# A change to a kernel

A Trainium2 kernel in Tile. Each change is traced through the code before it is run; then its result is given, and at the end why.

## The inputs

From the reference program:

~~~python
kernel_name = 'mk_decoder_preln_d2_seqx_r4_bdb4b0'
~~~

The reference program's inputs, by name, type and shape:

~~~text
x: float32 [32, 128, 256]
ctx_1024: float32 [32, 128, 256]
L0_attn_Wq: float32 [256, 256]
L0_attn_bq: float32 [256]
L0_attn_Wk: float32 [256, 256]
L0_attn_bk: float32 [256]
L0_attn_Wv: float32 [256, 256]
L0_attn_bv: float32 [256]
L0_xattn_W_Q: float32 [16, 256, 16]
L0_xattn_W_K: float32 [16, 256, 16]
L0_xattn_W_V: float32 [16, 256, 16]
L0_xattn_g_w: float32 [256, 256]
L0_xattn_g_b: float32 [256]
L0_xattn_out_w: float32 [256, 256]
L0_xattn_out_b: float32 [256]
L0_ffn_Wg: float32 [256, 8]
L0_ffn_W1: float32 [8, 256, 512]
L0_ffn_W2: float32 [8, 256, 512]
L0_ffn_W3: float32 [8, 512, 256]
L1_attn_omega_proj_w: float32 [2016, 256]
L1_attn_omega_proj_b: float32 [2016]
L1_attn_omega_out_w: float32 [256, 64]
L1_attn_omega_out_b: float32 [256]
L1_attn_vq_proj_in_w: float32 [64, 256]
L1_attn_vq_proj_in_b: float32 [64]
L1_attn_vq_proj_out_w: float32 [256, 64]
L1_attn_vq_proj_out_b: float32 [256]
L1_attn_codebook: float32 [64, 64]
L1_attn_omega_mix: float32 []
L1_attn_vq_mix: float32 []
L1_attn_norm_w: float32 [256]
L1_xattn_Wq: float32 [256, 256]
L1_xattn_bq: float32 [256]
L1_xattn_Wk: float32 [256, 16]
L1_xattn_bk: float32 [16]
L1_xattn_Wv: float32 [256, 16]
L1_xattn_bv: float32 [16]
L1_ffn_routing_W: float32 [8, 256]
L1_ffn_expert_bias: float32 [8]
L1_ffn_sW1: float32 [256, 128]
L1_ffn_sb1: float32 [128]
L1_ffn_sW2: float32 [128, 256]
L1_ffn_sb2: float32 [256]
L1_ffn_rW1: float32 [8, 256, 128]
L1_ffn_rb1: float32 [8, 128]
L1_ffn_rW2: float32 [8, 128, 256]
L1_ffn_rb2: float32 [8, 256]
~~~

## The kernel

This version passes the check below. Parts that the changes do not touch are left out, as marked.

~~~python
from contextlib import ExitStack
import concourse.bass as bass
from concourse import mybir
from concourse._compat import with_exitstack
from concourse.masks import make_identity
F32 = mybir.dt.float32
AF = mybir.ActivationFunctionType
ALU = mybir.AluOpType
AX = mybir.AxisListType
P = 128
B = 32
D = 256
NC = D // P
GB = 4
NG = B // GB
GT = GB * P
H = 16
HD = 16
E = 8
FF0 = 512
NF0 = FF0 // P
OM = 64
LN_EPS = 1e-5
GN_EPS = 1e-5
RMS_EPS = 1e-6
NORM_EPS = 1e-12
ROWS = dict(
    A_bq=(0, 256), B_gb=(256, 256), B_ob=(512, 256), E_bv=(768, 16), E_bq=(784, 256),
    F_eb=(1040, 8), F_sb2=(1048, 256), D_vib=(1304, 64), D_vob=(1368, 256),
)
N_ROWS = 1624
COLS = dict(A_bk=(0, 2), A_bv=(2, 2), E_bk=(4, 1), F_rb1=(5, 8), F_sb1=(13, 1))
N_COLS = 14
WB = dict(q=(0, 256), k=(256, 256), v=(512, 272), kr=(784, 128), g=(912, 256), o=(1168, 256))
N_WB = 1424
class K:
    def __init__(self, ctx, tc, ins, out):
        self.ctx, self.tc, self.nc, self.ins, self.out = ctx, tc, tc.nc, ins, out
        nc = self.nc
        self.const = const = ctx.enter_context(tc.tile_pool(name="const", bufs=1))
        self.ps = ctx.enter_context(
            tc.tile_pool(name="ps", bufs=4, space=bass.MemoryType.PSUM)
        )
        self.lnp = ctx.enter_context(tc.tile_pool(name="ln", bufs=2))
        self.n = 0
        self.x = [const.tile([P, GB, D], F32, name=f"x{g}", tag=f"x{g}") for g in range(NG)]
        self.load_x(0)
        self.rows = self.load("rows", [1, N_ROWS])
        self.cols = self.load("cols", [P, N_COLS])
        self.ident = const.tile([P, P], F32, name="ident", tag="ident")
        make_identity(nc, self.ident)
        self.ones = const.tile([1, P], F32, name="ones", tag="ones")
        nc.vector.memset(self.ones, 1.0)
        self.mhalf = const.tile([P, GB * H], F32, name="mhalf", tag="mhalf")
        nc.vector.memset(self.mhalf, -0.5)
        self.half = const.tile([P, GB * E], F32, name="half", tag="half")
        nc.vector.memset(self.half, 0.5)
        self.kp = [
            const.tile([P, GT], F32, name=f"kp{g}", tag=f"kp{g}") for g in range(NG)
        ]
        self.vp = [
            const.tile([P, GB, HD + 1], F32, name=f"vp{g}", tag=f"vp{g}") for g in range(NG)
        ]
        for t in self.vp:
            nc.gpsimd.memset(t[:, :, HD : HD + 1], 1.0)
    def load(self, name, shape):
        t = self.const.tile(shape, F32, name=f"w_{name}", tag=f"w_{name}")
        self.nc.sync.dma_start(out=t, in_=self.ins[name])
        return t
    def load_x(self, g):
        src = self.ins["x"].rearrange("b p d -> p b d")
        self.nc.sync.dma_start(out=self.x[g], in_=src[:, g * GB : (g + 1) * GB, :])
    def load_rest(self):
        for g in range(1, NG):
            self.load_x(g)
        self.wB = self.load("wB", [P, NC, N_WB])
        self.wg0 = self.load("wg0", [P, NC, E])
        self.tri = self.load("tri", [P, E, E])
        self.wE = self.load("wE", [P, NC, D])
        self.wr1 = self.load("wr1", [P, NC, E])
        self.rw1 = self.load("rw1", [P, E, NC, P])
        self.rw2 = self.load("rw2", [P, E, D])
        self.sw1 = self.load("sw1", [P, NC, P])
        self.sw2 = self.load("sw2", [P, D])
        self.rb2 = self.load("rb2", [E, D])
    def row(self, name):
        o, n = ROWS[name]
        return self.rows[0:1, o : o + n]
    def col(self, name, i=0):
        o = COLS[name][0] + i
        return self.cols[:, o : o + 1]
    def wb(self, name, c):
        o, n = WB[name]
        return self.wB[:, c, o : o + n]
    def bank(self, shape, tag="m"):
        self.n += 1
        return self.ps.tile(shape, F32, name=f"ps{self.n}", tag=tag)
    def rsqrt(self, out, in_, n):
        self.nc.gpsimd.tensor_tensor(out, in_, self.mhalf[: in_.shape[0], 0:n], ALU.pow)
    def bias_mm(self, out, name, m=P, stop=True):
        self.nc.tensor.matmul(out, lhsT=self.ones[0:1, 0:m], rhs=self.row(name), start=False, stop=stop)
    def project(self, out, xT, w, i, bias=None):
        for c in range(NC):
            self.nc.tensor.matmul(
                out, lhsT=xT[:, c, i * P : (i + 1) * P], rhs=w(c),
                start=c == 0, stop=c == NC - 1 and bias is None,
            )
        if bias is not None:
            self.bias_mm(out, bias)
    def layernorm(self, g, pool=None, name="h"):
        nc = self.nc
        x = self.x[g]
        st = self.lnp.tile([P, GB, 6], F32, name="ln_st")
        mv = self.lnp.tile([P, GB, 2], F32, name="ln_mv")
        ve = self.lnp.tile([P, GB], F32, name="ln_ve")
        rs = self.lnp.tile([P, GB], F32, name="ln_rs")
        h = (pool or self.lnp).tile([P, GB, D], F32, name=name)
        for i in range(GB):
            nc.vector.bn_stats(st[:, i, :], x[:, i, :])
            nc.vector.bn_aggr(mv[:, i, :], st[:, i, :])
        nc.vector.tensor_scalar_add(ve, mv[:, :, 1], LN_EPS)
        self.rsqrt(rs, ve, GB)
        for i in range(GB):
            nc.vector.tensor_scalar(
                h[:, i, :], x[:, i, :], mv[:, i, 0:1], rs[:, i : i + 1], ALU.subtract, ALU.mult
            )
        return h
    def transposed(self, out, h):
        nc = self.nc
        for c in range(NC):
            pt = self.bank([P, GB, P])
            for i in range(GB):
                nc.tensor.transpose(pt[:, i, :], h[:, i, c * P : (c + 1) * P], self.ident)
            to = out[:, c, :].rearrange("p (i t) -> p i t", i=GB)
            if c == 0:
                nc.scalar.copy(to, pt)
            else:
                nc.vector.tensor_copy(to, pt)
        return out
    def ranks(self, pool, v):
        nc = self.nc
        by_e = v.unsqueeze(3).to_broadcast([P, GB, E, E])
        by_j = v.unsqueeze(2).to_broadcast([P, GB, E, E])
        gt = pool.tile([P, GB, E, E], F32, name="rk_gt")
        eq = pool.tile([P, GB, E, E], F32, name="rk_eq")
        rank = pool.tile([P, GB, E], F32, name="rk")
        nc.vector.tensor_tensor(gt, by_j, by_e, ALU.is_gt)
        nc.vector.tensor_tensor(eq, by_j, by_e, ALU.is_equal)
        nc.vector.tensor_mul(eq, eq, self.tri.unsqueeze(1).to_broadcast([P, GB, E, E]))
        nc.vector.tensor_add(gt, gt, eq)
        nc.vector.tensor_reduce(rank, gt, AX.X, ALU.add)
        return rank
def stage_a(k):
    nc, tc = k.nc, k.tc
    with (
        tc.tile_pool(name="a1", bufs=1) as p1,
        tc.tile_pool(name="a2", bufs=2) as p2,
    ):
        wA = p1.tile([P, NC, 3 * D], F32, name="a_w")
        nc.scalar.dma_start(out=wA, in_=k.ins["wA"])
        k.load_rest()
        for g in range(NG):
            h = k.layernorm(g)
            hT = k.transposed(p2.tile([P, NC, GT], F32, name="a_hT"), h)
            soft = {}
            for what, w0 in (("k", D), ("v", 2 * D)):
                e = p2.tile([P, NC, GB, P], F32, name=f"a_e{what}")
                rs = p2.tile([P, NC, GB], F32, name=f"a_rs{what}")
                mx = p2.tile([P, NC, GB], F32, name=f"a_mx{what}")
                sm = p2.tile([P, NC, GB], F32, name=f"a_sm{what}")
# ... lines 171 to 189 left out
            eq = p2.tile([P, GB, D], F32, name="a_eq")
            mq = p2.tile([P, GB], F32, name="a_mq")
            sq = p2.tile([P, GB], F32, name="a_sq")
            rq = p2.tile([P, GB], F32, name="a_rq")
# ... lines 194 to 205 left out
            qT = p2.tile([P, NC, GB, P], F32, name="a_qT")
            for c in range(NC):
# ... lines 208 to 213 left out
                nc.gpsimd.tensor_tensor(
                    ev[:, c], ev[:, c], rv[:, c, :].unsqueeze(2).to_broadcast([P, GB, P]), ALU.mult
                )
            v = p2.tile([P, GB, D], F32, name="a_v")
            for i2 in range(GB // 2):
                pt = k.bank([P, 2, D])
                for u in range(2):
                    for c in range(NC):
                        nc.tensor.transpose(
                            pt[:, u, c * P : (c + 1) * P], ev[:, c, 2 * i2 + u, :], k.ident
                        )
                nc.scalar.copy(v[:, 2 * i2 : 2 * i2 + 2, :], pt)
            pa = k.bank([P, GB, P])
            for i in range(GB):
# ... lines 228 to 232 left out
            at = p2.tile([P, GB, P], F32, name="a_at")
            nc.scalar.copy(at, pa)
            for i2 in range(GB // 2):
                po = k.bank([P, 2, D])
                for u in range(2):
                    i = 2 * i2 + u
                    nc.tensor.matmul(po[:, u, :], lhsT=at[:, i, :], rhs=v[:, i, :], start=True, stop=True)
                for u in range(2):
                    i = 2 * i2 + u
                    nc.vector.scalar_tensor_tensor(
                        k.x[g][:, i, :], po[:, u, :], rq[:, i : i + 1], k.x[g][:, i, :],
                        ALU.mult, ALU.add,
                    )
def stage_b(k):
    nc, tc = k.nc, k.tc
    with (
        tc.tile_pool(name="b1", bufs=1) as p1,
        tc.tile_pool(name="b2", bufs=2) as p2,
    ):
        trig = p1.tile([P, 2, 2 * D], F32, name="b_trig")
        nc.sync.dma_start(out=trig, in_=k.ins["trig"])
        decay = p1.tile([P, 4, 4, P], F32, name="b_decay")
        nc.sync.dma_start(out=decay, in_=k.ins["decay"])
        cos, sin = trig[:, 0, :], trig[:, 1, :]
        sin2 = sin.rearrange("p (m two) -> p m two", two=2)
        pads = []
        for i in range(2):
            t = p1.tile([P, 2 * H, 2 * HD], F32, name=f"b_pad{i}")
            nc.gpsimd.memset(t, 0.0)
            pads.append(t)
        src = k.ins["ctx"].rearrange("b p d -> p b d")
        for g in range(NG):
            cg = p2.tile([P, GB, D], F32, name="b_c")
            nc.sync.dma_start(out=cg, in_=src[:, g * GB : (g + 1) * GB, :])
            cT = k.transposed(p2.tile([P, NC, GT], F32, name="b_cT"), cg)
            h = k.layernorm(g)
            hT = k.transposed(p2.tile([P, NC, GT], F32, name="b_hT"), h)
            pk = k.bank([P, GT])
            for c in range(NC):
                nc.tensor.matmul(pk, lhsT=k.wb("kr", c), rhs=cT[:, c, :], start=c == 0, stop=c == NC - 1)
            nc.scalar.activation(k.kp[g], pk, AF.Identity, bias=k.col("E_bk"))
            cen = p2.tile([P, GB, H, HD], F32, name="b_cen")
            gate = p2.tile([P, GB, D], F32, name="b_gate")
            for i in range(GB):
                pqk = k.bank([P, 2 * D])
                k.project(pqk[:, 0:D], hT, lambda c: k.wb("q", c), i)
                k.project(pqk[:, D : 2 * D], cT, lambda c: k.wb("k", c), i)
                pv = k.bank([P, D + HD])
                for c in range(NC):
                    nc.tensor.matmul(
                        pv, lhsT=cT[:, c, i * P : (i + 1) * P], rhs=k.wb("v", c), start=c == 0, stop=False
                    )
                k.bias_mm(pv[:, D : D + HD], "E_bv")
                v = p2.tile([P, D], F32, name="b_v")
                nc.scalar.copy(v, pv[:, 0:D])
                nc.scalar.copy(k.vp[g][:, i, 0:HD], pv[:, D : D + HD])
                ra = p2.tile([P, 2 * D], F32, name="b_ra")
                rb = p2.tile([P, 2 * D], F32, name="b_rb")
# ... lines 291 to 303 left out
                qkT = p2.tile([P, 2, 4, P], F32, name="b_qkT")
# ... lines 305 to 311 left out
                sim = p2.tile([P, 4, 4, P], F32, name="b_sim")
                for r in range(4):
                    rows = slice(32 * r, 32 * r + HD)
                    psim = k.bank([P, 4, P], "s")
                    for j in range(4):
# ... lines 317 to 319 left out
                        )
                    nc.vector.tensor_mul(sim[:, r], psim, decay[:, r])
                pr = k.bank([P, H, HD])
                for hh in range(H):
                    nc.tensor.matmul(
                        pr[:, hh, :], lhsT=sim[:, hh % 4, hh // 4, :], rhs=v[:, hh * HD : (hh + 1) * HD],
                        start=True, stop=True,
                    )
                mu = p2.tile([P, H], F32, name="b_mu")
                nc.vector.tensor_reduce(mu, pr, AX.X, ALU.add)
                nc.vector.tensor_scalar_mul(mu, mu, 1.0 / HD)
                nc.vector.tensor_sub(cen[:, i], pr, mu.unsqueeze(2).to_broadcast([P, H, HD]))
                pg = k.bank([P, D])
                k.project(pg, hT, lambda c: k.wb("g", c), i, "B_gb")
                nc.scalar.activation(gate[:, i, :], pg, AF.Silu)
            cen3 = cen.rearrange("p i h d -> p (i h) d")
            sq = p1.tile([P, GB * H, HD], F32, name="b_sq")
            nc.gpsimd.tensor_tensor(sq, cen3, cen3, ALU.mult)
            var = p2.tile([P, GB * H], F32, name="b_var")
            nc.vector.tensor_reduce(var, sq, AX.X, ALU.add)
            nc.vector.tensor_scalar(var, var, 1.0 / HD, GN_EPS, ALU.mult, ALU.add)
            rs = p2.tile([P, GB * H], F32, name="b_rs")
            k.rsqrt(rs, var, GB * H)
            nc.vector.tensor_mul(cen3, cen3, rs.unsqueeze(2).to_broadcast([P, GB * H, HD]))
            nc.gpsimd.tensor_tensor(gate, gate, cen.rearrange("p i h d -> p i (h d)"), ALU.mult)
            rT = k.transposed(p2.tile([P, NC, GT], F32, name="b_rT"), gate)
            for i2 in range(GB // 2):
                po = k.bank([P, 2, D])
                for u in range(2):
                    k.project(po[:, u, :], rT, lambda c: k.wb("o", c), 2 * i2 + u, "B_ob")
                xs = k.x[g][:, 2 * i2 : 2 * i2 + 2, :]
                nc.vector.tensor_add(xs, po, xs)
def stage_c(k):
    nc, tc = k.nc, k.tc
    with (
        tc.tile_pool(name="c1", bufs=1) as p1,
        tc.tile_pool(name="cw", bufs=2) as pw,
        tc.tile_pool(name="c2", bufs=2) as p2,
        tc.tile_pool(name="c3", bufs=3) as p3,
    ):
        hTs, ws = [], []
        for g in range(NG):
            h = k.layernorm(g)
            hT = k.transposed(p1.tile([P, NC, GT], F32, name=f"c_hT{g}"), h)
            hTs.append(hT)
            pl = k.bank([P, GB, E])
            for i in range(GB):
                k.project(pl[:, i, :], hT, lambda c: k.wg0[:, c, :], i)
            lg = p2.tile([P, GB, E], F32, name="c_lg")
            nc.vector.tensor_copy(lg, pl)
            rank = k.ranks(p2, lg)
            sel, top = [], []
            for n in range(2):
                s = p2.tile([P, GB, E], F32, name=f"c_sel{n}")
                nc.vector.tensor_single_scalar(s, rank, float(n), ALU.is_equal)
                m = p2.tile([P, GB, E], F32, name=f"c_m{n}")
                nc.vector.tensor_mul(m, s, lg)
                t = p2.tile([P, GB], F32, name=f"c_top{n}")
                nc.vector.tensor_reduce(t, m, AX.X, ALU.add)
                sel.append(s)
                top.append(t)
            ex = p2.tile([P, GB], F32, name="c_ex")
            nc.vector.tensor_sub(ex, top[1], top[0])
            nc.scalar.activation(ex, ex, AF.Exp)
            p = p2.tile([P, GB], F32, name="c_p")
            nc.vector.tensor_scalar_add(p, ex, 1.0)
            nc.vector.reciprocal(p, p)
            q = p2.tile([P, GB], F32, name="c_q")
            nc.vector.tensor_mul(q, ex, p)
            w = p1.tile([P, GB, E], F32, name=f"c_w{g}")
            nc.vector.tensor_mul(w, sel[0], p.unsqueeze(2).to_broadcast([P, GB, E]))
            nc.vector.tensor_mul(sel[1], sel[1], q.unsqueeze(2).to_broadcast([P, GB, E]))
            nc.vector.tensor_add(w, w, sel[1])
            ws.append(w)
        for e in range(E):
            w12 = pw.tile([P, 2, NC, FF0], F32, name="c_w12")
            nc.sync.dma_start(out=w12, in_=k.ins["w12"][e])
            w3 = pw.tile([P, NF0, D], F32, name="c_w3")
            nc.scalar.dma_start(out=w3, in_=k.ins["w3"][e])
            for g in range(NG):
                hid = p2.tile([P, NF0, GT], F32, name="c_hid")
                for f in range(NF0):
                    pu = [k.bank([P, GT], "s") for _ in range(2)]
                    for n in range(2):
                        for c in range(NC):
                            nc.tensor.matmul(
                                pu[n], lhsT=w12[:, n, c, f * P : (f + 1) * P], rhs=hTs[g][:, c, :],
                                start=c == 0, stop=c == NC - 1,
                            )
                    su = p3.tile([P, GT], F32, name="c_su")
                    nc.scalar.activation(su, pu[0], AF.Silu)
                    nc.vector.tensor_mul(hid[:, f, :], pu[1], su)
                for i2 in range(GB // 2):
                    py = k.bank([P, 2, D])
                    for u in range(2):
                        i = 2 * i2 + u
                        for f in range(NF0):
                            nc.tensor.matmul(
                                py[:, u, :], lhsT=hid[:, f, i * P : (i + 1) * P], rhs=w3[:, f, :],
                                start=f == 0, stop=f == NF0 - 1,
                            )
                    for u in range(2):
                        i = 2 * i2 + u
                        xs = k.x[g][:, i, :]
                        nc.vector.scalar_tensor_tensor(
                            xs, py[:, u, :], ws[g][:, i, e : e + 1], xs, ALU.mult, ALU.add
                        )
def stage_d(k):
    nc, tc = k.nc, k.tc
    NE = OM * OM
    with (
        tc.tile_pool(name="d1", bufs=1) as p1,
        ExitStack() as late,
    ):
        names = dict(vin=[P, NC, OM], vout=[OM, D], code=[OM, OM], wout=[OM, D], mix=[P, 2], normw=[P, D],
                     ob=[OM, D], oba=[OM, 2, OM], iota=[B, OM])
        w = {}
        for name, shape in names.items():
            w[name] = p1.tile(shape, F32, name=f"d_{name}")
            nc.scalar.dma_start(out=w[name], in_=k.ins[name])
        mean = p1.tile([P, 1], F32, name="d_mean")
        nc.vector.memset(mean, 1.0 / P)
        hm = p1.tile([P, NC, B], F32, name="d_hm")
        hmn = p1.tile([P, NC, B], F32, name="d_hmn")
        om = p1.tile([OM, B, OM], F32, name="d_om")
        ys = []
        with tc.tile_pool(name="dw", bufs=1) as pw:
            wu = pw.tile([P, NC, OM, OM], F32, name="d_wu")
            for c in range(NC):
                nc.sync.dma_start(out=wu[:, c], in_=k.ins["wu"][:, c])
            phm = k.bank([P, NC, B])
            for g in range(NG):
                y = k.layernorm(g, p1, f"d_y{g}")
                ys.append(y)
                for i in range(GB):
                    for c in range(NC):
                        b = g * GB + i
                        nc.tensor.matmul(
                            phm[:, c, b : b + 1], lhsT=y[:, i, c * P : (c + 1) * P], rhs=mean,
                            start=True, stop=True,
                        )
            nc.vector.tensor_copy(hm, phm)
            nc.vector.tensor_scalar_mul(hmn, hm, -1.0)
            ba = p1.tile([OM, OM], F32, name="d_ba")
            nc.vector.tensor_sub(ba, w["oba"][:, 0, :], w["oba"][:, 1, :])
            NJ = 512 // B
# ... lines 466 to 482 left out
        p2 = late.enter_context(tc.tile_pool(name="d2", bufs=2))
        G = p1.tile([OM, B, OM], F32, name="d_G")
        NB = 8
        for b8 in range(B // NB):
# ... lines 487 to 491 left out
            m2 = p2.tile([OM, NB, OM], F32, name="d_m2")
# ... lines 493 to 504 left out
        def normalized(v, n, name):
            sq = p1.tile([n, OM], F32, name=f"d_sq{name}")
            ss = p1.tile([n, 1], F32, name=f"d_ss{name}")
            nc.scalar.activation(sq, v, AF.Square, accum_out=ss)
            nc.gpsimd.tensor_tensor(ss, ss, k.half[0:n, 0:1], ALU.pow)
            nc.vector.tensor_scalar_max(ss, ss, NORM_EPS)
            nc.vector.reciprocal(ss, ss)
            vn = p1.tile([n, OM], F32, name=f"d_vn{name}")
            nc.vector.tensor_scalar_mul(vn, v, ss)
            return vn
        def flipped(v, n, name):
            pt = k.bank([OM, n])
            nc.tensor.transpose(pt, v, k.ident[0:n, 0:n])
            t = p1.tile([OM, n], F32, name=f"d_t{name}")
            nc.vector.tensor_copy(t, pt)
            return t
# ... lines 521 to 524 left out
        vi = p1.tile([B, OM], F32, name="d_vi")
# ... lines 526 to 530 left out
        sc = p1.tile([B, OM], F32, name="d_sc")
        nc.vector.tensor_copy(sc, psc)
        best = p1.tile([B, 1], F32, name="d_best")
        nc.vector.tensor_reduce(best, sc, AX.X, ALU.max)
        nc.vector.tensor_scalar(sc, sc, best, -float(OM), ALU.is_equal, ALU.mult)
        nc.vector.tensor_add(sc, sc, w["iota"])
# ... lines 537 to 541 left out
        vo = p1.tile([B, OM], F32, name="d_vo")
# ... lines 543 to 548 left out
        add = p1.tile([OM, D], F32, name="d_add")
# ... lines 550 to 555 left out
        for g in range(NG):
# ... lines 557 to 560 left out
            xh = p2.tile([OM, GB, P], F32, name="d_xh")
# ... lines 562 to 565 left out
            xr = p2.tile([OM, GB, P], F32, name="d_xr")
            nc.scalar.copy(xr, px)
            pick = p2.tile([OM, GB, P], F32, name="d_pick")
# ... lines 569 to 571 left out
            o = p2.tile([P, GB, D], F32, name="d_o")
            ss = p2.tile([P, GB], F32, name="d_ss")
            rs = p2.tile([P, GB], F32, name="d_rs")
            for i2 in range(GB // 2):
# ... lines 576 to 582 left out
                for u in range(2):
                    i = 2 * i2 + u
                    sq = p2.tile([P, D], F32, name="d_sqo")
# ... lines 586 to 593 left out
def stage_e(k):
    nc, tc = k.nc, k.tc
    with (
        tc.tile_pool(name="e1", bufs=1) as p1,
        tc.tile_pool(name="e2", bufs=2) as p2,
    ):
        pads = []
        for i in range(2):
            t = p1.tile([P, H, 2 * HD], F32, name=f"e_pad{i}")
            nc.gpsimd.memset(t, 0.0)
            pads.append(t)
        for g in range(NG):
            h = k.layernorm(g)
            hT = k.transposed(p2.tile([P, NC, GT], F32, name="e_hT"), h)
            for i in range(GB):
# ... lines 609 to 614 left out
                def turned(name):
                    pt = k.bank([P, 4, P])
                    for j in range(4):
                        nc.tensor.transpose(pt[:, j, :], flat[:, j * P : (j + 1) * P], k.ident)
                    t = p2.tile([P, 4, P], F32, name=name)
                    nc.scalar.copy(t, pt)
                    return t
# ... lines 622 to 632 left out
                e = p2.tile([P, H, P], F32, name="e_e")
# ... lines 634 to 645 left out
                rc = p2.tile([P, H], F32, name="e_rc")
                nc.vector.reciprocal(rc, po[:, :, HD])
                t = p2.tile([P, H, HD], F32, name="e_t")
# ... lines 649 to 651 left out
def stage_f(k):
    nc, tc = k.nc, k.tc
    with (
        tc.tile_pool(name="f1", bufs=1) as p1,
        tc.tile_pool(name="f2", bufs=2) as p2,
        tc.tile_pool(name="f3", bufs=3) as p3,
    ):
        hTs, cfs = [], []
        for g in range(NG):
            h = k.layernorm(g)
            hT = k.transposed(p1.tile([P, NC, GT], F32, name=f"f_hT{g}"), h)
# ... lines 663 to 666 left out
            lg = p2.tile([P, GB, E], F32, name="f_lg")
            nc.vector.tensor_copy(lg, pl)
            ex = p2.tile([P, GB, E], F32, name="f_ex")
            nc.vector.scalar_tensor_tensor(ex, lg, -1.0, lg, ALU.mult, ALU.min)
            nc.scalar.activation(ex, ex, AF.Exp)
            z = p2.tile([P, GB, E], F32, name="f_z")
# ... lines 673 to 675 left out
            z2 = p2.tile([P, GB, E], F32, name="f_z2")
            nc.vector.tensor_mul(z2, z, z)
            s = p2.tile([P, GB, E], F32, name="f_s")
# ... lines 679 to 684 left out
            act = p2.tile([P, GB, E], F32, name="f_act")
# ... lines 686 to 689 left out
            cf = p1.tile([P, GB, E], F32, name=f"f_cf{g}")
            nc.vector.scalar_tensor_tensor(cf, rank, 2.0, act, ALU.is_lt, ALU.mult)
            cfs.append(cf)
        for g in range(NG):
            def hidden(w, bias):
                ph = k.bank([P, GT], "s")
                for c in range(NC):
                    nc.tensor.matmul(ph, lhsT=w(c), rhs=hTs[g][:, c, :], start=c == 0, stop=c == NC - 1)
                hid = p3.tile([P, GT], F32, name="f_hid")
                nc.scalar.activation(hid, ph, AF.Silu, bias=bias)
                return hid
# ... lines 701 to 704 left out
            cfT = p2.tile([E, GB, P], F32, name="f_cfT")
# ... lines 706 to 717 left out
            for e in range(E):
                hid = hidden(lambda c: k.rw1[:, e, c, :], k.col("F_rb1", e))
                for i2 in range(GB // 2):
# ... lines 721 to 727 left out
                    for u in range(2):
                        i = 2 * i2 + u
                        xs = k.x[g][:, i, :]
                        nc.vector.scalar_tensor_tensor(
                            xs, py[:, u, :], cfs[g][:, i, e : e + 1], xs, ALU.mult, ALU.add
                        )
            store(k, g)
def store(k, g):
    to = k.out.rearrange("b p d -> p b d")
    k.nc.sync.dma_start(out=to[:, g * GB : (g + 1) * GB, :], in_=k.x[g])
STAGES = (stage_a, stage_b, stage_c, stage_d, stage_e, stage_f)
@with_exitstack
def kernel_body(ctx: ExitStack, tc, ins, out):
    k = K(ctx, tc, ins, out)
    for stage in STAGES:
        stage(k)
def constants():
    import numpy as np
    L = P
    base = (np.arange(0, HD, 2) + 0.4 * HD) / (1.4 * HD)
    power = (np.arange(-(L // 2), L - L // 2) / 512.0)[:, None]
    scale = base[None, :] ** power
    half = HD // 2
    ang = np.arange(L)[:, None] * (1.0 / 10000.0 ** (np.arange(half) / half))[None, :]
    sin, cos = np.sin(ang), np.cos(ang)
    sign = np.array([-1.0, 1.0])
    trig = np.empty((L, 2, 2, H, half, 2))
    for n, s in enumerate((scale, 1.0 / scale)):
        trig[:, 0, n] = (cos * s)[:, None, :, None]
        trig[:, 1, n] = (sin * s)[:, None, :, None] * sign
    gammas = 1.0 - np.exp(np.linspace(np.log(1.0 / 32.0), np.log(1.0 / 512.0), H))
    dist = np.arange(L)[None, :] - np.arange(L)[:, None]
    decay = np.where(dist >= 0, gammas[:, None, None] ** np.maximum(dist, 0), 0.0)
    decay = decay.reshape(4, 4, L, L).transpose(2, 1, 0, 3)
    tri = np.broadcast_to(np.tri(E, k=-1), (P, E, E))
    iota = np.broadcast_to(np.arange(OM), (B, OM))
    out = dict(trig=trig.reshape(L, 2, 2 * D), decay=decay, tri=tri, iota=iota)
    return {n: np.ascontiguousarray(a, np.float32) for n, a in out.items()}
def layout(inputs):
    import numpy as np
    a = {n: np.asarray(v) for n, v in inputs.items()}
    def chunks(w):
        return w.reshape(NC, P, -1).transpose(1, 0, 2)
    heads = lambda w: w.transpose(1, 0, 2).reshape(D, H * HD)
    rep_w = np.zeros((D, 4, 2 * HD), np.float32)
    rep_w[:, :, :HD] = a["L1_xattn_Wk"][:, None, :]
    rep_b = np.zeros((4, 2 * HD), np.float32)
    rep_b[:, :HD] = a["L1_xattn_bk"]
    rep_b[:, HD] = 1.0
    up_r, up_c = np.triu_indices(OM, k=1)
    wu = np.zeros((D, OM, OM), np.float32)
    wu[:, up_r, up_c] = a["L1_attn_omega_proj_w"].T
    bu = np.zeros((OM, OM), np.float32)
    bu[up_r, up_c] = a["L1_attn_omega_proj_b"]
    rows = np.concatenate([
        a["L0_attn_bq"], a["L0_xattn_g_b"], a["L0_xattn_out_b"], a["L1_xattn_bv"], a["L1_xattn_bq"],
        a["L1_ffn_expert_bias"], a["L1_ffn_sb2"], a["L1_attn_vq_proj_in_b"], a["L1_attn_vq_proj_out_b"],
    ])[None, :]
    cols = np.concatenate([
        a["L0_attn_bk"].reshape(NC, P).T, a["L0_attn_bv"].reshape(NC, P).T, rep_b.reshape(P, 1),
        a["L1_ffn_rb1"].T, a["L1_ffn_sb1"].reshape(P, 1),
    ], axis=1)
    w12 = np.stack([a["L0_ffn_W1"], a["L0_ffn_W2"]], axis=1)
    out = dict(
        x=a["x"], ctx=a["ctx_1024"], rows=rows, cols=cols,
        wA=chunks(np.concatenate([a["L0_attn_Wq"].T, a["L0_attn_Wk"].T, a["L0_attn_Wv"].T], axis=1)),
        wB=chunks(np.concatenate([
            heads(a["L0_xattn_W_Q"]), heads(a["L0_xattn_W_K"]), heads(a["L0_xattn_W_V"]), a["L1_xattn_Wv"],
            rep_w.reshape(D, P), a["L0_xattn_g_w"].T, a["L0_xattn_out_w"].T,
        ], axis=1)),
        wg0=chunks(a["L0_ffn_Wg"]),
        w12=w12.reshape(E, 2, NC, P, FF0).transpose(0, 3, 1, 2, 4),
        w3=a["L0_ffn_W3"].reshape(E, NF0, P, D).transpose(0, 2, 1, 3),
        wu=wu.reshape(NC, P, OM, OM).transpose(1, 0, 2, 3),
        oba=np.stack([bu, bu.T], axis=1),
        vin=chunks(a["L1_attn_vq_proj_in_w"].T), vout=a["L1_attn_vq_proj_out_w"].T,
        code=a["L1_attn_codebook"], wout=a["L1_attn_omega_out_w"].T,
        ob=np.broadcast_to(a["L1_attn_omega_out_b"], (OM, D)),
        normw=np.broadcast_to(a["L1_attn_norm_w"], (P, D)),
        mix=np.broadcast_to(np.stack([a["L1_attn_omega_mix"], a["L1_attn_vq_mix"]]).reshape(1, 2), (P, 2)),
        wE=chunks(a["L1_xattn_Wq"]),
        wr1=chunks(a["L1_ffn_routing_W"].T),
        rw1=a["L1_ffn_rW1"].reshape(E, NC, P, P).transpose(2, 0, 1, 3),
        rw2=a["L1_ffn_rW2"].transpose(1, 0, 2),
        sw1=chunks(a["L1_ffn_sW1"]), sw2=a["L1_ffn_sW2"], rb2=a["L1_ffn_rb2"],
    )
    out.update(constants())
    return {n: np.ascontiguousarray(v) for n, v in out.items()}
def kernel(**inputs):
    import concourse.bacc as _bacc
    import concourse.tile as _tile
    from concourse.bass_utils import run_bass_kernel_spmd as _run
    nc = _bacc.Bacc("TRN2", target_bir_lowering=False, num_devices=1)
    arrays, args = {}, {}
    for name, a in layout(inputs).items():
        arrays[f"in_{name}_dram"] = a
        args[name] = nc.dram_tensor(
            f"in_{name}_dram", a.shape, mybir.dt.from_np(a.dtype), kind="ExternalInput"
        ).ap()
    out = nc.dram_tensor("out_0_dram", (B, P, D), F32, kind="ExternalOutput").ap()
    with _tile.TileContext(nc) as tc:
        kernel_body(tc, args, out)
    r = _run(nc, [arrays], core_ids=[0])
    return r.results[0]["out_0_dram"]
~~~

## The check

Each version is built for the chip and then run in the instruction-level simulator with its race detector on. The run must end, and the outputs must be finite and agree with the reference within bounds. A version can fail by a data race, a semaphore race, a deadlock, NaN or inf, wrong values, a read of memory that it has not written, or a refusal by the build. The simulator fills memory that was never written with NaN and refuses most reads of bytes that still belong to an earlier tile. Tile gives a tile its slot at its first write; tiles of one tag take their slots in the order in which the code first writes them, while other ready work may be reordered; a deadlock over slots is found when the kernel is built.

## Change 1, to the kernel above

~~~diff
--- before.py
+++ after.py
@@ -4,6 +4,7 @@
 from concourse._compat import with_exitstack
 from concourse.masks import make_identity
 F32 = mybir.dt.float32
+I32 = mybir.dt.int32
 AF = mybir.ActivationFunctionType
 ALU = mybir.AluOpType
 AX = mybir.AxisListType
@@ -20,6 +21,9 @@
 FF0 = 512
 NF0 = FF0 // P
 OM = 64
+NBLK = 2 * B + E - 1
+NX = 2 * NC * FF0 + NF0 * D
+NREG = 24
 LN_EPS = 1e-5
 GN_EPS = 1e-5
 RMS_EPS = 1e-6
@@ -73,9 +77,10 @@
     def load_rest(self):
         for g in range(1, NG):
             self.load_x(g)
-        self.wB = self.load("wB", [P, NC, N_WB])
         self.wg0 = self.load("wg0", [P, NC, E])
         self.tri = self.load("tri", [P, E, E])
+    def load_late(self):
+        self.const = self.ctx.enter_context(self.tc.tile_pool(name="late", bufs=1))
         self.wE = self.load("wE", [P, NC, D])
         self.wr1 = self.load("wr1", [P, NC, E])
         self.rw1 = self.load("rw1", [P, E, NC, P])
@@ -249,6 +254,8 @@
         tc.tile_pool(name="b1", bufs=1) as p1,
         tc.tile_pool(name="b2", bufs=2) as p2,
     ):
+        k.wB = p1.tile([P, NC, N_WB], F32, name="b_w")
+        nc.sync.dma_start(out=k.wB, in_=k.ins["wB"])
         trig = p1.tile([P, 2, 2 * D], F32, name="b_trig")
         nc.sync.dma_start(out=trig, in_=k.ins["trig"])
         decay = p1.tile([P, 4, 4, P], F32, name="b_decay")
@@ -353,79 +360,175 @@
     nc, tc = k.nc, k.tc
     with (
         tc.tile_pool(name="c1", bufs=1) as p1,
-        tc.tile_pool(name="cw", bufs=2) as pw,
         tc.tile_pool(name="c2", bufs=2) as p2,
         tc.tile_pool(name="c3", bufs=3) as p3,
+        tc.tile_pool(name="cd", bufs=1, space=bass.MemoryType.DRAM) as pd,
     ):
-        hTs, ws = [], []
+        wx = p1.tile([P, E, NX], F32, name="c_wx")
+        for e in range(E):
+            nc.sync.dma_start(out=wx[:, e, :], in_=k.ins["wx"][e])
+        tri = p1.tile([P, P], F32, name="c_tri")
+        nc.sync.dma_start(out=tri, in_=k.ins["before"])
+        ones = p1.tile([P, P], F32, name="c_ones")
+        nc.vector.memset(ones, 1.0)
+        consts = p1.tile([P, E + 2 * NBLK], F32, name="c_consts")
+        nc.sync.dma_start(out=consts, in_=k.ins["cconst"])
+        region, blocks, last = consts[:, 0:E], consts[:, E : E + NBLK], consts[:, E + NBLK :]
+        xs = pd.tile([E * B * P, D], F32, name="c_xs")
+        ys = pd.tile([NBLK * P, D], F32, name="c_ys")
+        cum = p1.tile([P, B + 1, E], F32, name="c_cum")
+        nc.vector.memset(cum[:, 0, :], 0.0)
+        sel = [p1.tile([P, B, E], F32, name=f"c_sel{n}") for n in range(2)]
+        pos = [p1.tile([P, B], F32, name=f"c_pos{n}") for n in range(2)]
+        wt = [p1.tile([P, B], F32, name=f"c_wt{n}") for n in range(2)]
         for g in range(NG):
+            gs = slice(g * GB, (g + 1) * GB)
             h = k.layernorm(g)
-            hT = k.transposed(p1.tile([P, NC, GT], F32, name=f"c_hT{g}"), h)
-            hTs.append(hT)
+            hT = k.transposed(p2.tile([P, NC, GT], F32, name="c_hT"), h)
             pl = k.bank([P, GB, E])
             for i in range(GB):
                 k.project(pl[:, i, :], hT, lambda c: k.wg0[:, c, :], i)
             lg = p2.tile([P, GB, E], F32, name="c_lg")
             nc.vector.tensor_copy(lg, pl)
             rank = k.ranks(p2, lg)
-            sel, top = [], []
+            top = []
             for n in range(2):
-                s = p2.tile([P, GB, E], F32, name=f"c_sel{n}")
-                nc.vector.tensor_single_scalar(s, rank, float(n), ALU.is_equal)
+                nc.vector.tensor_single_scalar(sel[n][:, gs, :], rank, float(n), ALU.is_equal)
                 m = p2.tile([P, GB, E], F32, name=f"c_m{n}")
-                nc.vector.tensor_mul(m, s, lg)
+                nc.vector.tensor_mul(m, sel[n][:, gs, :], lg)
                 t = p2.tile([P, GB], F32, name=f"c_top{n}")
                 nc.vector.tensor_reduce(t, m, AX.X, ALU.add)
-                sel.append(s)
                 top.append(t)
             ex = p2.tile([P, GB], F32, name="c_ex")
             nc.vector.tensor_sub(ex, top[1], top[0])
             nc.scalar.activation(ex, ex, AF.Exp)
             p = p2.tile([P, GB], F32, name="c_p")
             nc.vector.tensor_scalar_add(p, ex, 1.0)
-            nc.vector.reciprocal(p, p)
-            q = p2.tile([P, GB], F32, name="c_q")
-            nc.vector.tensor_mul(q, ex, p)
-            w = p1.tile([P, GB, E], F32, name=f"c_w{g}")
-            nc.vector.tensor_mul(w, sel[0], p.unsqueeze(2).to_broadcast([P, GB, E]))
-            nc.vector.tensor_mul(sel[1], sel[1], q.unsqueeze(2).to_broadcast([P, GB, E]))
-            nc.vector.tensor_add(w, w, sel[1])
-            ws.append(w)
-        for e in range(E):
-            w12 = pw.tile([P, 2, NC, FF0], F32, name="c_w12")
-            nc.sync.dma_start(out=w12, in_=k.ins["w12"][e])
-            w3 = pw.tile([P, NF0, D], F32, name="c_w3")
-            nc.scalar.dma_start(out=w3, in_=k.ins["w3"][e])
-            for g in range(NG):
-                hid = p2.tile([P, NF0, GT], F32, name="c_hid")
+            nc.vector.reciprocal(wt[0][:, gs], p)
+            nc.vector.tensor_mul(wt[1][:, gs], ex, wt[0][:, gs])
+            both = p2.tile([P, GB, E], F32, name="c_both")
+            nc.vector.tensor_add(both, sel[0][:, gs, :], sel[1][:, gs, :])
+            for i in range(GB):
+                b = g * GB + i
+                nc.vector.tensor_add(cum[:, b + 1, :], cum[:, b, :], both[:, i, :])
+            pp = k.bank([P, GB, E])
+            nc.tensor.matmul(pp, lhsT=tri, rhs=both, start=True, stop=False)
+            nc.tensor.matmul(pp, lhsT=ones, rhs=cum[:, gs, :], start=False, stop=True)
+            at = p2.tile([P, GB, E], F32, name="c_at")
+            nc.vector.tensor_add(at, pp, region.unsqueeze(1).to_broadcast([P, GB, E]))
+            for n in range(2):
+                m = p2.tile([P, GB, E], F32, name=f"c_m{n}")
+                nc.vector.tensor_mul(m, sel[n][:, gs, :], at)
+                nc.vector.tensor_reduce(pos[n][:, gs], m, AX.X, ALU.add)
+                row = p2.tile([P, GB], I32, name=f"c_row{n}")
+                nc.vector.tensor_copy(row, pos[n][:, gs])
+                for i in range(GB):
+                    nc.gpsimd.indirect_dma_start(
+                        out=xs, out_offset=bass.IndirectOffsetOnAxis(ap=row[:, i : i + 1], axis=0),
+                        in_=h[:, i, :], in_offset=None,
+                    )
+        pn = k.bank([P, E])
+        nc.tensor.matmul(pn, lhsT=ones, rhs=cum[:, B, :], start=True, stop=True)
+        need = p1.tile([P, E, B], F32, name="c_need")
+        nc.vector.tensor_tensor(
+            need, pn.unsqueeze(2).to_broadcast([P, E, B]),
+            last[:, 0:B].unsqueeze(1).to_broadcast([P, E, B]), ALU.is_gt,
+        )
+        nb = p1.tile([P, E], F32, name="c_nb")
+        nc.vector.tensor_reduce(nb, need, AX.X, ALU.add)
+        end = p1.tile([P, E], F32, name="c_end")
+        nc.vector.tensor_copy(end[:, 0:1], nb[:, 0:1])
+        for e in range(1, E):
+            nc.vector.tensor_add(end[:, e : e + 1], end[:, e - 1 : e], nb[:, e : e + 1])
+        done = p1.tile([P, NBLK, E], F32, name="c_done")
+        nc.vector.tensor_tensor(
+            done, end.unsqueeze(1).to_broadcast([P, NBLK, E]),
+            blocks.unsqueeze(2).to_broadcast([P, NBLK, E]), ALU.is_le,
+        )
+        be = p1.tile([P, NBLK], F32, name="c_be")
+        nc.vector.tensor_reduce(be, done, AX.X, ALU.add)
+        nc.vector.tensor_scalar_min(be, be, float(E - 1))
+        nc.vector.tensor_mul(done, done, nb.unsqueeze(1).to_broadcast([P, NBLK, E]))
+        br = p1.tile([P, NBLK], F32, name="c_br")
+        nc.vector.tensor_reduce(br, done, AX.X, ALU.add)
+        nc.vector.tensor_sub(br, blocks, br)
+        nc.vector.tensor_scalar(br, br, 0.0, float(B - 1), ALU.max, ALU.min)
+        nc.vector.scalar_tensor_tensor(br, be, float(B), br, ALU.mult, ALU.add)
+        bei = p1.tile([P, NBLK], I32, name="c_bei")
+        nc.vector.tensor_copy(bei, be)
+        bri = p1.tile([P, NBLK], I32, name="c_bri")
+        nc.vector.tensor_copy(bri, br)
+        off = p1.tile([P, E], F32, name="c_off")
+        nc.vector.tensor_sub(off, end, nb)
+        nc.vector.scalar_tensor_tensor(off, off, float(P), region, ALU.mult, ALU.subtract)
+        back = []
+        for n in range(2):
+            nc.vector.tensor_mul(sel[n], sel[n], off.unsqueeze(1).to_broadcast([P, B, E]))
+            t = p1.tile([P, B], F32, name=f"c_t{n}")
+            nc.vector.tensor_reduce(t, sel[n], AX.X, ALU.add)
+            nc.vector.tensor_add(t, t, pos[n])
+            i32 = p1.tile([P, B], I32, name=f"c_back{n}")
+            nc.vector.tensor_copy(i32, t)
+            back.append(i32)
+        xrows = xs.rearrange("(n p) d -> n p d", p=P)
+        why = "counts of tokens, held to the table's range by min and max on the chip"
+        for b0 in range(0, NBLK, NREG):
+            n = min(NREG, NBLK - b0)
+            _, es = nc.values_load_multi_w_load_instructions(
+                bei[0:1, b0 : b0 + n], engines=[mybir.EngineType.PE], min_val=0, max_val=E - 1,
+                skip_runtime_bounds_check_because=why,
+            )
+            _, rs = nc.values_load_multi_w_load_instructions(
+                bri[0:1, b0 : b0 + n], engines=[mybir.EngineType.SP], min_val=0, max_val=E * B - 1,
+                skip_runtime_bounds_check_because=why,
+            )
+            for j in range(n):
+                blk = b0 + j
+                xb = p3.tile([P, D], F32, name="c_xb")
+                nc.sync.dma_start(out=xb, in_=xrows[bass.ds(rs[j], 1), :, :].rearrange("n p d -> p (n d)"))
+                pt = k.bank([P, NC, P])
+                for c in range(NC):
+                    nc.tensor.transpose(pt[:, c, :], xb[:, c * P : (c + 1) * P], k.ident)
+                xT = p3.tile([P, NC, P], F32, name="c_xT", bufs=2)
+                nc.scalar.copy(xT, pt)
+                pu = [k.bank([P, FF0], "s") for _ in range(2)]
+                for u in range(2):
+                    for c in range(NC):
+                        o = (2 * c + u) * FF0
+                        nc.tensor.matmul(
+                            pu[u], lhsT=xT[:, c, :], rhs=wx[:, bass.ds(es[j], 1), o : o + FF0].rearrange("p n f -> p (n f)"),
+                            start=c == 0, stop=c == NC - 1,
+                        )
+                su = p3.tile([P, FF0], F32, name="c_su", bufs=2)
+                nc.scalar.activation(su, pu[0], AF.Silu)
+                nc.vector.tensor_mul(su, pu[1], su)
+                ph = k.bank([P, NF0, P])
                 for f in range(NF0):
-                    pu = [k.bank([P, GT], "s") for _ in range(2)]
-                    for n in range(2):
-                        for c in range(NC):
-                            nc.tensor.matmul(
-                                pu[n], lhsT=w12[:, n, c, f * P : (f + 1) * P], rhs=hTs[g][:, c, :],
-                                start=c == 0, stop=c == NC - 1,
-                            )
-                    su = p3.tile([P, GT], F32, name="c_su")
-                    nc.scalar.activation(su, pu[0], AF.Silu)
-                    nc.vector.tensor_mul(hid[:, f, :], pu[1], su)
-                for i2 in range(GB // 2):
-                    py = k.bank([P, 2, D])
-                    for u in range(2):
-                        i = 2 * i2 + u
-                        for f in range(NF0):
-                            nc.tensor.matmul(
-                                py[:, u, :], lhsT=hid[:, f, i * P : (i + 1) * P], rhs=w3[:, f, :],
-                                start=f == 0, stop=f == NF0 - 1,
-                            )
-                    for u in range(2):
-                        i = 2 * i2 + u
-                        xs = k.x[g][:, i, :]
-                        nc.vector.scalar_tensor_tensor(
-                            xs, py[:, u, :], ws[g][:, i, e : e + 1], xs, ALU.mult, ALU.add
-                        )
+                    nc.tensor.transpose(ph[:, f, :], su[:, f * P : (f + 1) * P], k.ident)
+                hid = p3.tile([P, NF0, P], F32, name="c_hid", bufs=2)
+                nc.vector.tensor_copy(hid, ph)
+                py = k.bank([P, D])
+                for f in range(NF0):
+                    o = 2 * NC * FF0 + f * D
+                    nc.tensor.matmul(
+                        py, lhsT=hid[:, f, :], rhs=wx[:, bass.ds(es[j], 1), o : o + D].rearrange("p n f -> p (n f)"),
+                        start=f == 0, stop=f == NF0 - 1,
+                    )
+                yb = p3.tile([P, D], F32, name="c_yb", bufs=2)
+                nc.scalar.copy(yb, py)
+                nc.sync.dma_start(out=ys[blk * P : (blk + 1) * P, :], in_=yb)
+        for b in range(B):
+            for n in range(2):
+                yg = p3.tile([P, D], F32, name=f"c_yg{n}")
+                nc.gpsimd.indirect_dma_start(
+                    out=yg, out_offset=None,
+                    in_=ys, in_offset=bass.IndirectOffsetOnAxis(ap=back[n][:, b : b + 1], axis=0),
+                )
+                x = k.x[b // GB][:, b % GB, :]
+                nc.vector.scalar_tensor_tensor(x, yg, wt[n][:, b : b + 1], x, ALU.mult, ALU.add)
 def stage_d(k):
     nc, tc = k.nc, k.tc
+    k.load_late()
     NE = OM * OM
     with (
         tc.tile_pool(name="d1", bufs=1) as p1,
@@ -761,7 +864,10 @@
     decay = decay.reshape(4, 4, L, L).transpose(2, 1, 0, 3)
     tri = np.broadcast_to(np.tri(E, k=-1), (P, E, E))
     iota = np.broadcast_to(np.arange(OM), (B, OM))
-    out = dict(trig=trig.reshape(L, 2, 2 * D), decay=decay, tri=tri, iota=iota)
+    before = np.triu(np.ones((P, P)), k=1)
+    cconst = np.concatenate([np.arange(E) * B * P, np.arange(NBLK), np.arange(NBLK) * P])
+    cconst = np.broadcast_to(cconst, (P, cconst.size))
+    out = dict(before=before, cconst=cconst, trig=trig.reshape(L, 2, 2 * D), decay=decay, tri=tri, iota=iota)
     return {n: np.ascontiguousarray(a, np.float32) for n, a in out.items()}
 def layout(inputs):
     import numpy as np
@@ -796,8 +902,10 @@
             rep_w.reshape(D, P), a["L0_xattn_g_w"].T, a["L0_xattn_out_w"].T,
         ], axis=1)),
         wg0=chunks(a["L0_ffn_Wg"]),
-        w12=w12.reshape(E, 2, NC, P, FF0).transpose(0, 3, 1, 2, 4),
-        w3=a["L0_ffn_W3"].reshape(E, NF0, P, D).transpose(0, 2, 1, 3),
+        wx=np.concatenate([
+            w12.reshape(E, 2, NC, P, FF0).transpose(0, 3, 2, 1, 4).reshape(E, P, -1),
+            a["L0_ffn_W3"].reshape(E, NF0, P, D).transpose(0, 2, 1, 3).reshape(E, P, -1),
+        ], axis=2),
         wu=wu.reshape(NC, P, OM, OM).transpose(1, 0, 2, 3),
         oba=np.stack([bu, bu.T], axis=1),
         vin=chunks(a["L1_attn_vq_proj_in_w"].T), vout=a["L1_attn_vq_proj_out_w"].T,
~~~

### Trace

**Step 1. The diff, hunk by hunk.**
- Constants: `I32`, `NBLK = 2*32+8-1 = 71`, `NX = 2*2*512+4*256 = 3072`, `NREG = 24`.
- `load_rest` loses `wB`. `load_late` opens pool `late` and loads `wE` through `rb2`.
- `stage_b` loads `k.wB` into its own pool `b1`.
- `stage_c` is rewritten. It has all experts in `wx`, a routing pass that scatters rows of `h` to DRAM tile `xs`, 71 blocks with register-selected input and expert, a result table `ys`, and a gather per token and choice. Pool `cw` goes.
- `stage_d` calls `k.load_late()` first.
- `constants` adds `before` and `cconst`. `layout` replaces `w12` and `w3` by `wx`.

**Step 2. Moved weights.** Does anything read `wB` or the late weights before their load? `k.wb(...)` is printed only in `stage_b`, after `nc.sync.dma_start(out=k.wB, ...)`. The names `wE`, `wr1`, `rw1`, `rw2`, `sw1`, `sw2`, `rb2` belong to stages e and f, which follow `stage_d`. Parts of those stages are left out. The `late` pool is entered on `ctx` after stage c's `with` has closed and before d's pools open, so the nesting is last-in, first-out.

**Step 3. SBUF sum in stage c, bytes per partition, padded to 32.**
- const: x 32768, rows 6496, cols 64, ident 512, ones 512, mhalf 256, half 128, kp 16384, vp 8*288 = 2304, wg0 64, tri 256. Sum 59744.
- ln: (96+32+32+32+4096)*2 = 8576.
- c1: wx 8*3072*4 = 98304, tri and ones 1024, consts 608, cum 1056, sel 2048, pos and wt 512, need 1024, nb and end 64, done 2272, be/br/bei/bri 1152, off 32, t and back 512. Sum 108608.
- c2: hT 4096, lg 128, rk_gt and rk_eq 2048, rk 128, m 256, top 64, ex and p 64, both and at 256, row 64. 7104*2 = 14208.
- c3: xb 3072, xT 2048, su 4096, hid 4096, yb 2048, yg 6144. Sum 21504.

The total is 212640. The Trainium skill's SBUF page gives 224 KiB less 16 KiB of descriptor scratch, which is 212992. It fits only narrowly, so a small hidden reservation could matter, but none is shown.

**Step 4. PSUM.** Tags `m` and `s` have four slots each, eight banks in all. `pu` takes `[P, 512]` fp32, exactly one bank; `pt`, `ph` and `py` are at most one bank. In block j, two `s` slots are live and `m` slots are taken in the order pt, ph, py, each freed by a copy. No cycle forms.

**Step 5. Weight layout.** `w12.reshape(E,2,NC,P,FF0).transpose(0,3,2,1,4)` gives `[E,P,NC,2,FF0]`, so chunk (c,u) starts at `(2*c+u)*FF0`, which the matmul uses. w3 chunk f starts at `2048+f*256`, as in `o = 2*NC*FF0 + f*D`. The layout agrees.

**Step 6. Positions.** Is a row ever written twice? `before = triu(k=1)` is 1 where k<m, so the first matmul counts earlier tokens of the same sequence. `ones` with `cum[:, gs, :]` adds earlier sequences. For g=0, `cum[:,0]` is the memset zero and `cum[:,1..3]` are written by the adds just above. For g=7, slices 28..31 are read. `cum[:, B, :]` is read after the loop and is written at b=31. Positions are `4096*e + count`, unique and below 32768, so scatter indices do not repeat in one DMA. The two matmuls form one group in one bank, start then stop.

**Step 7. Block table.** `need` compares counts with 128*j for j=0..31, so `nb = ceil(count/128)`. `end` is the running sum. For block blk, `be` counts experts with `end <= blk`, and `br = blk - start`. Past the last used block, `be` is 8 clamped to 7 and `br` runs from 0, within expert 7's region. `bri <= 7*32+31 = 255`. `off = (end-nb)*128 - region`, so `back = start*128 + index`, below 9088. All 71 blocks of `ys` are written before gathers. The indices are right.

**Step 8. Vector and scalar operands.** `at` has one PSUM input, and so has `need`. `nc.vector.tensor_mul(su, pu[1], su)` has one PSUM and one SBUF input. GpSimd touches only SBUF and DRAM in the indirect DMAs. Indirect DMA on GpSimd is the placement the skill's DMA page asks for. These are legal.

**Step 9. Registers.** 24 values are loaded on PE and 24 on SP for blocks 0..23, 24..47 and 48..70 (23). Each is used on its own engine: `es` in matmuls, `rs` in the sync DMA. How many registers the builder has free is not stated, so no fault follows.

**Step 10. Order over DRAM.** Scatters write tile `xs`, reads come through `xs.rearrange(...)`, and `ys` is written by sync and read by GpSimd. Both are pool tiles, so accesses are tracked and waits generated on completion. No race is visible.

**Step 11. Who writes every byte of `xs` that is read?** The sole writer is the scatter, `out=xs ... in_=h[:, i, :]`. It sends 32*128*2 = 8192 rows in total. No memset or fill DMA of `xs` exists. Region e receives rows `4096*e .. 4096*e+count_e-1`.

The reader takes whole blocks: `xrows[bass.ds(rs[j], 1), :, :]` brings in 128 rows. Suppose count_0 = 1000: nb = 8 and block 7 reads rows 896..1023 of region 0, while rows 1000..1023 have no writer. The middle and last experts behave likewise. Only if all eight counts were multiples of 128 would every row read be written, and routed counts from drawn data will not be.

**Step 12. What does the unwritten tail do?** In the simulator those rows are NaN. If the load lets them through, `xb` gets them, and `nc.tensor.transpose(pt..., xb...)` feeds them to PE. If the transpose multiplies by the identity as `in.T @ identity`, NaN times 0 spoils every token of the block. If it passes data through, the NaN stays in its token column: column m of `xT` gives row m of `pu`, Silu, row m of `py`, and a row of `ys` that no `back` index names. The final values would then be clean, but the read of never-written rows has still happened. No line masks or clears them.

**Step 13. Remaining place.** The final gather has `yg` with three slots per tag, and the update of `k.x` is in order on Vector. `wt[0] = 1/(1+ex)` and `wt[1] = ex*wt[0]` match the old weights. This closes.

**Step 14. Weighing.** Arithmetic, layout, space and order hold on the printed lines. The certain fault on every schedule is the partial block: the load of `xb` reads rows of `xs` that nothing wrote. It is met first at the first expert's last block. The same event could be reported as NaN on the way, but its origin is the unwritten read. A pass remains possible only if DRAM scratch is not held to that rule and the transpose isolates the rows. The forecast is a failure as a read of never-written memory.

Verdict before the run: it reads memory that it has not written, or goes out of bounds (chance of passing: 22 in 100).

### Result

The version produced NaN or inf.

~~~text
NonfiniteError: c_xs_4753 has 11520 nan elements, 35.15625%
~~~

## Trying a fix

Step 11 found this fault. In the message, 11520 elements at 35.15625% make a read of 32768, which is one `[P, D]` block: 45 of its 128 rows of `c_xs` had no writer. A repair must write every row of `xs` before the scatters; masking `xb` would come after the bad read.

~~~diff
--- before.py
+++ after.py
@@ -376,4 +376,9 @@
         region, blocks, last = consts[:, 0:E], consts[:, E : E + NBLK], consts[:, E + NBLK :]
         xs = pd.tile([E * B * P, D], F32, name="c_xs")
+        need = p1.tile([P, E, B], F32, name="c_need")
+        nc.vector.memset(need, 0.0)
+        zeros = need.rearrange("p e b -> p (e b)")
+        for n in range(E * B):
+            nc.sync.dma_start(out=xs[n * P : (n + 1) * P, :], in_=zeros)
         ys = pd.tile([NBLK * P, D], F32, name="c_ys")
         cum = p1.tile([P, B + 1, E], F32, name="c_cum")
@@ -430,5 +435,4 @@
         pn = k.bank([P, E])
         nc.tensor.matmul(pn, lhsT=ones, rhs=cum[:, B, :], start=True, stop=True)
-        need = p1.tile([P, E, B], F32, name="c_need")
         nc.vector.tensor_tensor(
             need, pn.unsqueeze(2).to_broadcast([P, E, B]),
~~~

All 256 blocks of `xs` become zero, including those of region 7 that surplus table entries read. `need` holds exactly `D` elements per partition, so it lends the zeros without adding to the 212640 bytes; its later write waits for the fills. The new risk is the order of fills, scatters and register-selected reads on `xs`, which Tile should track by tile. A second fault in the gather or registers may still be hidden, but a pass is more likely. Chance of passing: 77 in 100.

The patched version passed the check.

The pass confirms that unwritten rows were the fault and that zeroing `xs` first cures it; the patched version was not run on a chip. "A repair must write every row of `xs` before the scatters" is too strong: only rows that a block loads need a writer, and tails could be zeroed after the scatters, once `pn` gives the counts. Given up: scatters that need not wait for 256 fills, of whose 32768 rows the scatters overwrite 8192.

## Why change 1 failed

The deciding rule comes from the check: memory that was never written holds NaN, so each row that a block loads needs a writer, whether or not a later index uses its result. Before the change no DRAM scratch stood between layer norm and experts: the matmuls read `hTs[g]`, which `transposed` had filled for every token.

On a chip (not run) the tail would be stale DRAM. No `back` index names those result rows, so finite garbage is dropped. Stale NaN or inf bits could spoil real tokens if the transpose multiplies, as `out = in.T @ identity` suggests, so harm is unclear.

The trace in hindsight. Step 11 decided it, though it left out the spare blocks of step 7: they read region 7 from its start and can also meet rows with no writer. The form that step 14 gave first, "a read of never-written memory", is false: the message is a NonfiniteError, the form that step 14 named as the alternative. That the first expert's last block is met first is not shown, since the message names no block. Step 12's doubt about the transpose stays open, because the message names `c_xs` itself, and the patched version feeds zeros. Step 3's narrow margin did not stop the build, and the patch adds no bytes. Step 9 left the free registers unknown; the patched version passes with the same `NREG`. Step 10's order over DRAM held in the passing run, with the race detector on.

To carry over. When a change packs a data-dependent number of rows into a scratch table and reads it in fixed blocks, check that something writes each partial block's tail and whatever the spare blocks read, even if no later index uses those results.
